# A change to a kernel

A Trainium2 kernel in raw Bass. Each change is traced through the code before it is run; then its result is given, and at the end why.

## The inputs

The reference program's inputs, by name, type and shape:

~~~text
L0_attn_x: float32 [8, 512, 128]
L0_attn_Wqkv: float32 [384, 128]
L0_attn_Wo: float32 [128, 128]
L0_ffn_Wqkv: float32 [6, 128, 3072]
L0_ffn_q_scale: float32 [6, 64]
L0_ffn_k_scale: float32 [6, 64]
L0_ffn_Wo: float32 [6, 1024, 128]
L0_ffn_ln_g: float32 [6, 128]
L0_ffn_ln_b: float32 [6, 128]
L0_ffn_W1: float32 [6, 128, 682]
L0_ffn_b1: float32 [6, 682]
L0_ffn_W2: float32 [6, 341, 128]
L0_ffn_b2: float32 [6, 128]
~~~

## The kernel

This version passes the check below. Parts that the changes do not touch are left out, as marked.

~~~python
from contextlib import ExitStack
import concourse.bass as bass
import numpy as np
from concourse import mybir
F32 = mybir.dt.float32
BF16 = mybir.dt.bfloat16
ALU = mybir.AluOpType
ACT = mybir.ActivationFunctionType
AX = mybir.AxisListType
P = 128
BATCH, SEQ = 8, 512
NBLK = SEQ // P
MASKED = -1e30
MASKED1 = -1e28
H1, DH1 = 16, 8
QUAD = 4
NQ = H1 // QUAD
ITERS = 4
SCALE1 = float(1.0 / DH1 ** 0.5)
UNIT = [P * (u + 1) for u in range(NBLK)]
OFF = [sum(UNIT[:u]) for u in range(NBLK)]
ROW = sum(UNIT)
NU = QUAD * NBLK
VW = DH1 + 1
ACT_SQ = [(t, h) for t in range(ITERS) for pair in (0, 1) for h in (2 * pair, 2 * pair + 1)
          if h % 2 == 1 or (h == 0 and t % 2 == 0)]
DVE_SQ = [(t, h) for t in range(ITERS) for pair in (0, 1) for h in (2 * pair, 2 * pair + 1)
          if (t, h) not in ACT_SQ]
PIECES = [(0, 3), (OFF[2], 3), (OFF[3], 4)]
BLOCKS = [[(0, 0), (1, 0), (1, 1)], [(2, k) for k in range(3)], [(3, k) for k in range(4)]]
NPC = len(PIECES)
DEPTH, H2, DH2, WIN = 6, 16, 64, 32
HALF = DH2 // 2
INNER = H2 * DH2
GRP = 4
NG = H2 // GRP
FFN = 341
FCH = [128, 128, FFN - 256]
QK_SCALE = 8.0
LN_SCALE = float(2.0 ** 36)
NWQ = 3 * GRP * DH2
STEPS = DEPTH * BATCH
NVEC = 13
HIST = STEPS + BATCH
C_ID, C_CM, C_WM, C_BO, C_AV, C_RO = 0, 128, 256, 768, 896, 1024
NCONST = C_RO + 4 * SEQ
def stage1(nc, x, consts, w1qk, w1vo, x1d, hist):
    with ExitStack() as ctx:
        def sb(name, shape, dt=F32):
            return ctx.enter_context(nc.sbuf_tensor(name, shape, dt))
        def ps(name, shape):
            return ctx.enter_context(nc.psum_tensor(name, shape, F32))
        def sem(name):
            return ctx.enter_context(nc.semaphore(name))
# ... lines 55 to 70 left out
        S = sb("S", [P, 2, QUAD, ROW])
        R = sb("R", [P, QUAD, ROW])
        W = sb("W", [P, QUAD, ROW])
        WT = sb("WT", [P, 2, SEQ])
# ... lines 75 to 81 left out
        step = sb("step", [P, 2, NU])
# ... lines 83 to 118 left out
        M_PRO, M_B = 9, 13
        E_PRO, E_B = 9, 12
        LN = 8
        block = ctx.enter_context(nc.Block())
        @block.sync
        def _(sp):
            sp.dma_start(ident[:, :], consts[:, C_ID:C_ID + P]).then_inc(const_in, 16)
            sp.dma_start(cmask[:, :], consts[:, C_CM:C_CM + P]).then_inc(const_in, 16)
            sp.dma_start(wqk[:, :, :, :], w1qk).then_inc(const_in, 16)
            sp.dma_start(wvo[:, :, :], w1vo).then_inc(const_in, 16)
            sp.dma_start(xin[:, :, :], x[0].rearrange("(k p) d -> p k d", p=P)).then_inc(xin_in, 16)
            def tokens(t, i):
                return t[bass.ds(i, 1)].rearrange("a (k p) d -> p (a k) d", p=P)
            def store(b):
                sp.wait_ge(s_x1, b + 1)
                sp.dma_start(tokens(x1d, b - 1), x1[:, :, :]).then_inc(x1_out, 16)
                sp.wait_ge(s_mev, b * E_B + E_PRO + 2)
                sp.dma_start(hist[bass.ds(b - 1, 1)].rearrange("a p n -> (a p) n"), houtT[:, :])\
                  .then_inc(hist_out, 16)
            def sequence(b, last=False):
                first = isinstance(b, int) and b == 0
                if not first:
                    sp.wait_ge(s_x1, b)
                    sp.dma_start(xres[:, :, :], tokens(x, b - 1)).then_inc(xres_in, 16)
                sp.wait_ge(s_ln[0], b * LN + LN)
                if last:
                    sp.sem_inc(xin_in, 16)
                else:
                    sp.dma_start(xin[:, :, :], tokens(x, b + 1)).then_inc(xin_in, 16)
                if not first:
                    store(b)
            sequence(0)
            with sp.Fori(1, BATCH - 1) as b:
                sequence(b)
            sequence(BATCH - 1, last=True)
            sp.wait_ge(s_x1, BATCH)
            sp.dma_start(xres[:, :, :], tokens(x, BATCH - 1)).then_inc(xres_in, 16)
            store(BATCH)
            sp.wait_ge(x1_out, 16 * BATCH + 32)
            sp.wait_ge(hist_out, 16 * BATCH + 32)
        @block.tensor
        def _(pe):
            def m_free(n_ev):
                pe.wait_ge(s_mev, n_ev)
            def turn_h(base):
                pe.wait_ge(s_ln[0], base[1])
                m_free(base[0])
                for k in range(NBLK):
                    mm = pe.transpose(psM[:, k * P:(k + 1) * P], hin[:, k, :], ident[:, :])
                mm.then_inc(s_m, 1)
            def project(which, j, n_ev):
                m_free(n_ev)
                pe.matmul(psM[:, :], wqk[:, which, j, :], hT[:, :], start=True, stop=True).then_inc(s_m, 1)
            def scores(N, j, h):
                for u in range(NBLK):
                    pe.wait_ge(s_evac, N * NU + h * NBLK + u + 1)
                    pe.matmul(psS[:, u, 0:UNIT[u]], qT[32 * h:32 * h + DH1, j, u * P:(u + 1) * P],
                              kT[32 * h:32 * h + DH1, j, 0:UNIT[u]], start=True, stop=True)
                    pe.matmul(psS[:, u, u * P:UNIT[u]], identb[:, :], cmaskb[:, :],
                              start=False, stop=True, skip_group_check=True).then_inc(s_score, 1)
            def turn(N, h, i):
                t = N * QUAD * NPC + h * NPC + i
                if i == 0:
                    pe.wait_ge(s_w, N * QUAD + h + 1)
                pe.wait_ge(s_trev, t + 1)
                c, n = PIECES[i]
                for m in range(n):
                    mm = pe.transpose(psT[:, (h * NPC + i) % 2, m * P:(m + 1) * P],
                                      W[:, h, c + m * P:c + (m + 1) * P], ident[:, :])
                mm.then_inc(s_tr, 1)
            def weigh(N, jprev, h, i):
                t = N * QUAD * NPC + h * NPC + i
                pe.wait_ge(s_trev, t + 3)
                if h == 0 and i == 0:
                    pe.wait_ge(s_attn, N + 1)
                for m, (u, k) in enumerate(BLOCKS[i]):
                    head = jprev * QUAD + h
                    o = (u * QUAD + h) * VW
                    mm = pe.matmul(psO[:, o:o + VW], WT[:, (h * NPC + i) % 2, m * P:(m + 1) * P],
                                   vals[:, k, head, :], start=(k == 0), stop=(k == u))
                mm.then_inc(s_pv, 1)
            def head_out(N, jprev, h):
                for i in range(NPC):
                    turn(N, h, i)
                    if i:
                        weigh(N, jprev, h, i - 1)
                weigh(N, jprev, h, NPC - 1)
            def turn_attn(b):
                pe.wait_ge(s_attn, b * NQ + 2)
                m_free(b * E_B + E_PRO)
                for k in range(NBLK):
                    mm = pe.transpose(psM[:, k * P:(k + 1) * P], attn[:, k, :], ident[:, :])
                mm.then_inc(s_m, 1)
            def out_project(b):
                m_free(b * E_B + E_PRO + 1)
                for k in range(NBLK):
                    mm = pe.matmul(psM[:, k * P:(k + 1) * P], attnT[:, k * P:(k + 1) * P], wvo[:, 1, :],
                                   start=True, stop=True)
                mm.then_inc(s_m, 1)
            def turn_out(b):
                pe.wait_ge(s_ln[1], b * LN + LN)
                for k in range(NBLK):
                    mm = pe.transpose(psM[:, k * P:(k + 1) * P], hout[:, k, :], ident[:, :])
                mm.then_inc(s_m, 1)
            def values(b):
                m_free(b * E_B + E_PRO + 2)
                for k in range(NBLK):
                    mm = pe.matmul(psM[:, k * P:(k + 1) * P], hT[:, k * P:(k + 1) * P], wvo[:, 0, :],
                                   start=True, stop=True)
                mm.then_inc(s_m, 1)
# ... lines 229 to 241 left out
            with pe.Fori(0, BATCH) as b:
                for j in range(NQ):
                    N = b * NQ + j
# ... lines 245 to 282 left out
        def _(act):
            def evac(dst, n):
                act.wait_ge(s_m, n)
                nc.scalar.copy(dst, psM[:, :]).then_inc(s_mev, 1)
            def evac_values(n):
                act.wait_ge(s_m, n)
                nc.scalar.copy(vals[:, :, :, 0:DH1], psM[:, :].rearrange("p (k h d) -> p k h d", k=NBLK, h=H1))\
                    .then_inc(s_mev, 1)
            def evac_out(b):
                act.wait_ge(hist_out, b * 16 + 16)
                evac(houtT[:, :], b * M_B + M_PRO + 3)
            def rstd(which, n):
                act.wait_ge(s_ln[which], n)
                nc.scalar.activation(var[which][:, 1, :], var[which][:, 0, :], ACT.Abs_reciprocal_sqrt,
                                     bias=zero[:, 0:1]).then_inc(s_rs[which], 1)
            def pieces(N, h):
                for i in range(NPC):
                    t = N * QUAD * NPC + h * NPC + i
                    n = PIECES[i][1] * P
                    act.wait_ge(s_tr, t + 1)
                    act.wait_ge(s_pv, t + 1)
                    nc.scalar.copy(WT[:, (h * NPC + i) % 2, 0:n], psT[:, (h * NPC + i) % 2, 0:n])\
                        .then_inc(s_trev, 1)
# ... lines 306 to 312 left out
            with act.Fori(0, BATCH) as b:
                for j in range(NQ):
                    N = b * NQ + j
# ... lines 316 to 368 left out
        def _(pool):
            nc.gpsimd.memset(W[:, :, :], 1.0)
            nc.gpsimd.memset(vals[:, :, :, :], 1.0)
            nc.gpsimd.memset(xres[:, :, :], 1.0)
            nc.gpsimd.memset(zero[:, :], 0.0).then_inc(cleared, 1)
            pool.wait_ge(cleared, 1)
            pool.sem_inc(s_w, QUAD)
            pool.sem_inc(xres_in, 16)
            pool.sem_inc(x1_out, 32)
            pool.sem_inc(hist_out, 32)
            pool.sem_inc(s_evac, NBLK)
            pool.sem_inc(s_trev, 2)
            pool.sem_inc(s_pv, 2)
            pool.sem_inc(s_attn, 1)
            with pool.Fori(0, BATCH * NQ) as N:
                for h in range(QUAD):
                    pool.wait_ge(s_root, (N * (ITERS + 1) + ITERS) * NU + (h + 1) * NBLK)
                    pool.wait_ge(s_tr, N * QUAD * NPC + (h + 1) * NPC)
                    nc.gpsimd.tensor_tensor(W[:, h, :], R[:, h, :], R[:, h, :], ALU.mult).then_inc(s_w, 1)
        @block.vector
        def _(dve):
            def ln_stats(which, src, n):
                s = s_ln[which]
                for k in range(NBLK):
                    ins = nc.vector.bn_stats(out=stat[which][:, k, :], in_=src[:, k, :])
                ins.then_inc(s, 1)
                dve.wait_ge(s, n + 1)
                nc.vector.memset(var[which][:, 1, :], 1.0)
                for k in range(NBLK):
                    ins = nc.vector.bn_aggr(out=mv[which][:, k, :], in_=stat[which][:, k, :])
                ins.then_inc(s, 1)
                dve.wait_ge(s, n + 2)
                nc.vector.tensor_scalar(var[which][:, 0, :], mv[which][:, :, 1], 1e-5, None, ALU.add).then_inc(s, 1)
            def ln_apply(which, src, dst, n, nrs):
                s = s_ln[which]
# ... lines 404 to 417 left out
            def scores_in(N, par, h):
                for u in range(NBLK):
                    c = slice(OFF[u], OFF[u] + UNIT[u])
                    i = h * NBLK + u
                    dve.wait_ge(s_score, N * NU + i + 1)
                    nc.vector.tensor_scalar(S[:, par, h, c], psS[:, u, 0:UNIT[u]], SCALE1, None, ALU.mult,
                                            ALU.max, accum_out=smax[:, par, i:i + 1]).then_inc(s_evac, 1)
            def first_lam(N, par):
                dve.wait_ge(s_evac, N * NU + NU + NBLK)
                nc.vector.tensor_scalar(lam[:, par, :], smax[:, par, :], 1.0, None, ALU.add).then_inc(s_lam0, 1)
            def newton(N, par, t, pair):
                heads = (2 * pair, 2 * pair + 1)
# ... lines 430 to 451 left out
                dve.wait_ge(s_sq2, (n + 1) * 2 * NBLK)
                nc.vector.reciprocal(step[:, 0, c], sum2[:, c]).then_inc(s_step, 1)
                dve.wait_ge(s_step, n * 2 + 1)
                nc.vector.scalar_tensor_tensor(out=step[:, 1, c], in0=sum1[:, c], scalar=-1.0, in1=step[:, 0, c],
                                               op0=ALU.add, op1=ALU.mult).then_inc(s_step, 1)
                dve.wait_ge(s_step, n * 2 + 2)
                nc.vector.tensor_tensor(lam[:, par, c], lam[:, par, c], step[:, 1, c], ALU.add).then_inc(s_lam, 1)
            def quad_out(N, jprev):
                o = psO[:, 0:NBLK * QUAD * VW].rearrange("p (u h v) -> p u h v", u=NBLK, h=QUAD)
                dve.wait_ge(s_pv, N * QUAD * NPC + QUAD * NPC + 2)
                nc.vector.reciprocal(rden[:, :, :], o[:, :, :, DH1]).then_inc(s_rden, 1)
                dve.wait_ge(s_rden, N + 1)
                a = attn[:, :, jprev * QUAD * DH1:(jprev + 1) * QUAD * DH1].rearrange("p u (h d) -> p u h d", h=QUAD)
                nc.vector.tensor_tensor(a, o[:, :, :, 0:DH1],
                                        rden[:, :, :].unsqueeze(3).broadcast_to([P, NBLK, QUAD, DH1]),
                                        ALU.mult).then_inc(s_attn, 1)
            def residual(b):
                dve.wait_ge(s_m, b * M_B + M_PRO + 2)
                dve.wait_ge(xres_in, b * 16 + 16)
                dve.wait_ge(x1_out, b * 16 + 16)
                nc.vector.tensor_tensor(x1[:, :, :], psM[:, :].rearrange("p (k d) -> p k d", k=NBLK),
                                        xres[:, :, :], ALU.add).then_inc(s_x1, 1)
                dve.wait_ge(s_x1, b + 1)
# ... lines 475 to 485 left out
            with dve.Fori(0, BATCH) as b:
                for j in range(NQ):
                    N = b * NQ + j
# ... lines 489 to 510 left out
def stage2(nc, consts, wqkv, wod, w1d, w2d, vecd, hist):
    with ExitStack() as ctx:
        def sb(name, shape, dt=F32):
            return ctx.enter_context(nc.sbuf_tensor(name, shape, dt))
        def ps(name, shape):
            return ctx.enter_context(nc.psum_tensor(name, shape, F32))
        def sem(name):
            return ctx.enter_context(nc.semaphore(name))
        wg = sb("wg", [P, NG, NWQ])
        wo = sb("wo", [P, INNER // P, P])
        w1 = sb("w1", [P, 2 * FFN])
        w2 = sb("w2", [P, 3, P])
        vec = sb("vec", [P, NVEC])
# ... lines 524 to 529 left out
        tab = sb("tab", [P, 2, 2, 2, SEQ])
        xs = sb("xs", [P, SEQ + 1])
        xr = sb("xr", [P, SEQ])
        xm = sb("xm", [P, SEQ + 1])
        sq = sb("sq", [P, 2, 2, SEQ])
        sqs = sb("sqs", [P, 2, SEQ])
        m1 = sb("m1", [P, 2, 2, SEQ])
        m2 = sb("m2", [P, 2, 2, SEQ])
        lnn = sb("lnn", [P, 2, SEQ])
        rn = sb("rn", [P, 2, SEQ])
        nf = sb("nf", [P, 2, 2, SEQ])
        qn = sb("qn", [P, 2, 2, SEQ])
        kn = sb("kn", [P, 2, 2, WIN + SEQ])
        sm = sb("sm", [P, 2, SEQ])
        pr = sb("pr", [P, 2, 2, SEQ])
        mx = sb("mx", [P, 16])
        sums = sb("sums", [P, 16])
        rsum = sb("rsum", [P, 16])
        pT = sb("pT", [P, 2, SEQ])
        v = sb("v", [P, NBLK, INNER])
        vr = sb("vr", [P, NBLK, INNER])
        oT = sb("oT", [P, INNER // P, SEQ])
# ... lines 552 to 565 left out
        vecq_in = sem("vecq_in")
        xs_in = sem("xs_in")
        xr_in = sem("xr_in")
        x_out = sem("x_out")
        q_in = [sem("q_in0"), sem("q_in1")]
        vr_in = [sem("vr_in0"), sem("vr_in1")]
        s_tab = sem("s_tab")
        s_proj = sem("s_proj")
        s_sq = sem("s_sq")
        s_rot = sem("s_rot")
# ... lines 576 to 593 left out
        s_v = sem("s_v")
# ... lines 595 to 610 left out
        held = {e: sem(f"held_{e}") for e in ("pe", "pool", "dve", "sp")}
        block = ctx.enter_context(nc.Block())
        def slot(t, i):
            return t[bass.ds(i, 1)].rearrange("a p n -> (a p) n")
        EVAC = {"mean": (s_xc, 1, 1), "var": (s_lnv, 1, 1), "wo": (s_xm, 1, 1), "out": (s_xo, 1, 2),
# ... lines 616 to 619 left out
        LOOP = ["score0", "norm0", "v0", "v1", "turn0", "weigh0",
                "score1", "norm1", "turn1", "weigh1", "wo",
                "score2", "mean", "norm2", "v2", "v3", "var", "turn2", "weigh2",
                "score3", "norm3", "gate0", "gate1", "up0", "up1", "turn3", "weigh3", "out"]
        TAIL = ["score0", "turn0", "weigh0", "turn1", "weigh1", "wo", "mean", "var",
                "gate0", "gate1", "up0", "up1", "out"]
        assert len(LOOP) % 2 == 0
        def bank(tasks, name):
            return gp[tasks.index(name) % 2]
        @block.sync
        def _(sp):
# ... lines 631 to 634 left out
            def load_early(l):
                it = l * BATCH
                sp.wait_ge(s_tab, l * 8 + 8)
                sp.dma_start(vecq[:, :], slot(vecd, l)[:, 9:13]).then_inc(vecq_in, 16)
                for g in range(NG):
                    sp.wait_ge(s_proj, it * 8 + 2 * g + 2)
                    sp.sem_inc(held["sp"], 1)
                    sp.wait_ge(s_v, it * 4 + (2 if g < 2 else 4))
                    sp.dma_start(wg[:, g, :], slot(wqkv, l)[:, g * NWQ:(g + 1) * NWQ]).then_inc(wg_in[g], 16)
            def load_late(it, l):
                sp.wait_ge(s_xo, it + 2)
                sp.dma_start(wo[:, :, :], wod[bass.ds(l, 1)].rearrange("a p c n -> p (a c) n")).then_inc(late_in, 16)
                sp.dma_start(w1[:, :], slot(w1d, l)).then_inc(late_in, 16)
                sp.dma_start(w2[:, :, :], w2d[bass.ds(l, 1)].rearrange("a p c n -> p (a c) n")).then_inc(late_in, 16)
                sp.dma_start(vec[:, :], slot(vecd, l)).then_inc(late_in, 16)
            def rotated(it, g):
                p = g % 2
                sp.wait_ge(s_nf, it * 8 + 2 * g + 3)
                sp.sem_inc(held["sp"], 1)
                sp.wait_ge(s_sc, it * 4 + g + 1)
                for h in range(GRP):
                    hh, b = h // 2, h % 2
                    for half in range(2):
                        r = 64 * b + 32 * half
                        sp.dma_start(qn[r:r + 32, p, hh, :], nf[32 * h:32 * h + 32, 0, half, :]).then_inc(q_in[p], 16)
                        sp.dma_start(kn[r:r + 32, p, hh, WIN:WIN + SEQ], nf[32 * h:32 * h + 32, 1, half, :])\
                          .then_inc(q_in[p], 16)
            def rolled(it, half):
                c = slice(half * SEQ, (half + 1) * SEQ)
                sp.wait_ge(s_vev, it * 4 + 2 * half + 2)
                sp.dma_start(vr[0:P - WIN, :, c], v[WIN:P, :, c]).then_inc(vr_in[half], 16)
                sp.dma_start(vr[P - WIN:P, 0:NBLK - 1, c], v[0:WIN, 1:NBLK, c]).then_inc(vr_in[half], 16)
                sp.dma_start(vr[P - WIN:P, NBLK - 1, c], v[0:WIN, 0, c]).then_inc(vr_in[half], 16)
            def step(it, late=None):
                sp.wait_ge(x_out, it * 16 + 16)
                sp.wait_ge(s_v, it * 4 + 4)
                sp.wait_ge(s_proj, it * 8 + 8)
                sp.dma_start(xs[0:64, 0:SEQ], slot(hist, it)[0:64, :]).then_inc(xs_in, 16)
                sp.dma_start(xs[64:P, 1:SEQ], slot(hist, it)[64:P, 0:SEQ - 1]).then_inc(xs_in, 16)
                rotated(it, 0)
                rolled(it, 0)
                rotated(it, 1)
                sp.wait_ge(s_xm, it + 1)
                sp.dma_start(xr[:, :], slot(hist, it)).then_inc(xr_in, 16)
                rotated(it, 2)
                rolled(it, 1)
                rotated(it, 3)
                if not (isinstance(it, int) and it == 0):
                    sp.wait_ge(s_xo, it + 2)
                    sp.dma_start(slot(hist, it + (BATCH - 1)), xo[:, :]).then_inc(x_out, 16)
                if late is not None:
                    load_late(it, late)
            load_early(0)
            step(0, 0)
            with sp.Fori(1, BATCH) as b:
                step(b)
            with sp.Fori(1, DEPTH) as l:
                load_early(l)
                step(l * BATCH, l)
                with sp.Fori(1, BATCH) as b:
                    step(l * BATCH + b)
            sp.wait_ge(s_xo, STEPS + 2)
            sp.dma_start(slot(hist, STEPS + BATCH - 1), xo[:, :]).then_inc(x_out, 16)
            sp.wait_ge(x_out, STEPS * 16 + 32)
        @block.tensor
        def _(pe):
            def take(tasks, name, it):
                i = tasks.index(name)
                if i >= 2:
                    s, per, k = EVAC[tasks[i - 2]]
                    pe.wait_ge(s, it * per + k)
                else:
                    s, per, k = EVAC[LOOP[i - 2]]
                    pe.wait_ge(s, it * per + k - per)
                return gp[i % 2]
            def project(it, g, which):
                pe.wait_ge(s_rot, it * 8 + 2 * g + which + 1)
                for half in range(2):
                    c = which * 2 * P + half * P
                    mm = pe.matmul(pj[which][:, half, :], wg[:, g, c:c + P], xs[:, 0:SEQ], start=True, stop=True)
                mm.then_inc(s_proj, 1)
            def norms(it, g, out):
                for which in range(2):
                    pe.wait_ge(s_sqs, it * 8 + 2 * g + which + 3)
                    mm = pe.matmul(out[:, which, :], ones4[:, :], sqs[:, which, :], start=True, stop=True)
                mm.then_inc(s_norm, 1)
            def scores(it, g, out):
                p = (g - 1) % 2
                pe.wait_ge(q_in[p], it * 512 + 256 * (g // 2 + 1))
                pe.sem_inc(held["pe"], 1)
                for k in range(NBLK):
                    for s in range(2):
                        for par in range(2):
                            w = (4 * k + 1 + 2 * s + par) % (SEQ // WIN)
                            for hh in range(2):
                                for b in range(2):
                                    o = 32 * (2 * hh + par)
                                    mm = pe.matmul(out[o:o + 32, b, (2 * k + s) * 64:(2 * k + s + 1) * 64],
                                                   qn[64 * b:64 * b + 64, p, hh, w * WIN:(w + 1) * WIN],
                                                   kn[64 * b:64 * b + 64, p, hh, w * WIN:(w + 2) * WIN],
                                                   start=True, stop=True, tile_position=(64 * b, o))
                mm.then_inc(s_sc, 1)
            def turn(it, g, out):
                pe.wait_ge(s_pr, it * 4 + g + 1)
                for b in range(2):
                    for k in range(NBLK):
                        mm = pe.transpose(out[:, b, k * P:(k + 1) * P], pr[:, g % 2, b, k * P:(k + 1) * P], ident[:, :])
                mm.then_inc(s_pT, 1)
            def weigh(it, g, out):
                pe.wait_ge(s_pTev, it * 4 + g + 1)
                if g % 2 == 0:
                    half = (g + 2) % 4 // 2
                    pe.wait_ge(vr_in[half], it * 48 + (48 if half else 96))
                pe.sem_inc(held["pe"], 1)
                for k in range(NBLK):
                    for par in range(2):
                        src = vr if par else v
                        for hh in range(2):
                            for s in range(2):
                                for b in range(2):
                                    c = (GRP * ((g - 2) % NG) + 2 * hh + b) * DH2
                                    o = (hh * 8 + k * 2 + par) * WIN
                                    r = k * P + (2 * hh + par) * WIN
                                    mm = pe.matmul(out[64 * b:64 * b + 64, s, o:o + WIN],
                                                   src[64 * s:64 * s + 64, k, c:c + DH2],
                                                   pT[64 * s:64 * s + 64, b, r:r + WIN],
                                                   start=True, stop=True, tile_position=(64 * s, 64 * b))
                mm.then_inc(s_pv, 1)
            def values(half, part, out):
                for i in range(2):
                    k = 2 * part + i
                    mm = pe.matmul(out[:, i, :], xs[:, k * P:(k + 1) * P],
                                   wg[:, 2 * half:2 * half + 2, 4 * P:6 * P], start=True, stop=True)
                mm.then_inc(s_v, 1)
            def out_project(it, out):
                pe.wait_ge(s_oT, it * 8 + 6)
                for c in range(INNER // P):
                    mm = pe.matmul(out[:, 0, :], wo[:, c, :], oT[:, c, :], start=(c == 0), stop=(c == INNER // P - 1))
                mm.then_inc(s_wo, 1)
            def average(src, ready, n, out, done):
                pe.wait_ge(ready, n)
                pe.matmul(out[:, 0, :], avg[:, :], src, start=True, stop=True).then_inc(done, 1)
            def hidden(first, chunks, out):
                for i, c in enumerate(chunks):
                    mm = pe.matmul(out[0:FCH[c], i, :], w1[:, first + c * P:first + c * P + FCH[c]], xn[:, :],
                                   start=True, stop=True)
                mm.then_inc(s_w1, 1)
            def ffn(it, tasks):
                pe.wait_ge(s_xn, it + 1)
                for name, first, chunks in (("gate0", FFN, (0, 1)), ("gate1", FFN, (2,)), ("up0", 0, (0, 1)), ("up1", 0, (2,))):
                    hidden(first, chunks, take(tasks, name, it))
            def ffn_out(it, out):
                pe.wait_ge(s_ug, it * 3 + 3)
                for c, n in enumerate(FCH):
                    mm = pe.matmul(out[:, 0, :], w2[0:n, c, :], gl[0:n, c, :], start=(c == 0), stop=(c == 2))
                mm.then_inc(s_w2, 1)
            def step(it, l):
                for g in range(NG):
                    pe.wait_ge(wg_in[g], l * 16 + 16)
                    if g % 2 == 0:
                        pe.wait_ge(wg_in[g + 1], l * 16 + 16)
                    if g == 0:
                        pe.wait_ge(xs_in, it * 32 + 32)
                    project(it, g, 0)
                    project(it, g, 1)
                    scores(it, g, take(LOOP, f"score{g}", it))
                    if g == 2:
                        average(xm[:, 0:SEQ], s_xm, it + 1, take(LOOP, "mean", it), s_mean)
                    norms(it, g, take(LOOP, f"norm{g}", it))
                    if g % 2 == 0:
                        values(g // 2, 0, take(LOOP, f"v{g}", it))
                        values(g // 2, 1, take(LOOP, f"v{g + 1}", it))
                    if g == 2:
                        average(xc2[:, :], s_xc2, it + 1, take(LOOP, "var", it), s_var)
                    if g == 3:
                        ffn(it, LOOP)
                    turn(it, g, take(LOOP, f"turn{g}", it))
                    weigh(it, g, take(LOOP, f"weigh{g}", it))
                    if g == 1:
                        out_project(it, take(LOOP, "wo", it))
                ffn_out(it, take(LOOP, "out", it))
                pe.wait_ge(late_in, l * 64 + 64)
# ... lines 817 to 832 left out
        def _(act):
            def squares(it, g, which):
                act.wait_ge(s_proj, it * 8 + 2 * g + which + 9)
                act.wait_ge(s_sqs, it * 8 + 2 * g + which + 1)
                nc.scalar.activation(sq[:, which, :, :], pj[which][:, :, :], ACT.Square).then_inc(s_sq, 1)
            def inverse_norms(it, g):
                act.wait_ge(s_norm, it * 4 + g + 2)
                nc.scalar.activation(lnn[:, :, :], bank(LOOP, f"norm{g}")[:, :, :], ACT.Ln, scale=LN_SCALE,
                                     bias=cst[:, 0:1]).then_inc(s_lnn, 1)
                act.wait_ge(s_lnn, it * 4 + g + 1)
                act.wait_ge(s_nf, it * 8 + 2 * g + 1)
                nc.scalar.activation(rn[:, :, :], lnn[:, :, :], ACT.Exp, scale=-0.5, bias=cst[:, 2:3]).then_inc(s_rn, 1)
            def values(it, n):
                half, part = n // 2, n % 2
                act.wait_ge(s_v, it * 4 + n + 5)
                act.wait_ge(vr_in[half], it * 48 + 48)
                nc.scalar.copy(v[:, 2 * part:2 * part + 2, half * SEQ:(half + 1) * SEQ], bank(LOOP, f"v{n}")[:, :, :])\
                    .then_inc(s_vev, 1)
            def exponentials(it, g):
                act.wait_ge(s_sub, it * 4 + g + 1)
                act.wait_ge(s_pT, it * 4 + g + 1)
                nc.scalar.activation(pr[:, (g - 1) % 2, :, :], sm[:, :, :], ACT.Exp, scale=QK_SCALE).then_inc(s_exp, 1)
            def turned(it, g, tasks):
                act.wait_ge(s_pT, it * 4 + g + 2)
                act.wait_ge(s_pv, it * 4 + g + 1)
                nc.scalar.copy(pT[:, :, :], bank(tasks, f"turn{g}")[:, :, :]).then_inc(s_pTev, 1)
            def squared_deviation(it):
                act.wait_ge(s_xc, it + 1)
                nc.scalar.activation(xc2[:, :], xc[:, :], ACT.Square).then_inc(s_xc2, 1)
            def inverse_deviation(it, tasks):
                act.wait_ge(s_var, it + 1)
                nc.scalar.activation(lnv[:, :], bank(tasks, "var")[:, 0, :], ACT.Ln, bias=cst[:, 1:2]).then_inc(s_lnv, 1)
                act.wait_ge(s_lnv, it + 1)
                nc.scalar.activation(rstd[:, :], lnv[:, :], ACT.Exp, scale=-0.5).then_inc(s_rstd, 1)
            def gelu(it, tasks):
                for c, n in enumerate(FCH):
                    act.wait_ge(s_w1, it * 4 + 1 + c // 2)
                    act.wait_ge(s_w2, it + 1)
                    nc.scalar.activation(gl[0:n, c, :], bank(tasks, f"gate{c // 2}")[0:n, c % 2, :], ACT.Gelu,
                                         bias=vec[0:n, 6 + c:7 + c]).then_inc(s_gl, 1)
            act.wait_ge(cleared, 2)
            with act.Fori(0, DEPTH) as l:
                with act.Fori(0, BATCH) as b:
                    it = l * BATCH + b
                    nc.scalar.preload_act_table_set("natural_log_exp_and_others")
                    for g in range(NG):
                        squares(it, g, 0)
                        squares(it, g, 1)
                        inverse_norms(it, g)
                        if g == 2:
                            squared_deviation(it)
                        if g % 2 == 0:
                            values(it, g)
                            values(it, g + 1)
                        if g == 2:
                            inverse_deviation(it, LOOP)
                        exponentials(it, g)
                        if g == 3:
                            gelu(it, LOOP)
                        turned(it, g, LOOP)
                    act.wait_ge(late_in, l * 64 + 64)
            it = STEPS
            nc.scalar.preload_act_table_set("natural_log_exp_and_others")
            exponentials(it, 0)
            turned(it, 0, TAIL)
            turned(it, 1, TAIL)
            squared_deviation(it)
            inverse_deviation(it, TAIL)
            gelu(it, TAIL)
        @block.gpsimd
        def _(pool):
            def square_sums(it, g, which):
                pool.wait_ge(s_sq, it * 8 + 2 * g + which + 1)
                pool.wait_ge(s_norm, it * 4 + g + 1)
                nc.gpsimd.tensor_tensor(sqs[:, which, :], sq[:, which, 0, :], sq[:, which, 1, :], ALU.add).then_inc(s_sqs, 1)
            def rotate(it, g, which):
                pool.wait_ge(s_rot, it * 8 + 2 * g + which + 3)
                for half in range(2):
                    ins = nc.gpsimd.tensor_tensor(m1[:, which, half, :], m1[:, which, half, :],
                                                  m2[:, which, 1 - half, :], ALU.add)
                ins.then_inc(s_add, 1)
            def less_max(it, g):
                pool.wait_ge(s_max, it * 4 + g + 1)
                x = sm[:, :, :].rearrange("p b (c j) -> p (b c) j", j=64)
                nc.gpsimd.tensor_tensor(x, x, mx[:, :].unsqueeze(2).broadcast_to([P, 16, 64]), ALU.subtract).then_inc(s_sub, 1)
            def normalise(it, g):
                pool.wait_ge(s_rsum, it * 4 + g + 1)
                x = pr[:, (g - 1) % 2, :, :].rearrange("p b (c j) -> p (b c) j", j=64)
                nc.gpsimd.tensor_tensor(x, x, rsum[:, :].unsqueeze(2).broadcast_to([P, 16, 64]), ALU.mult).then_inc(s_pr, 1)
            def affine(it):
                pool.wait_ge(s_xcr, it + 1)
                pool.sem_inc(held["pool"], 1)
                nc.gpsimd.tensor_scalar(xn[:, :], xc2[:, :], vec[:, 0:1], vec[:, 1:2], ALU.mult, ALU.add).then_inc(s_xn, 1)
            for t in (xm[:, :], xr[:, :], xs[:, :], qn[:, :, :, :], kn[:, :, :, :], pr[:, :, :, :], wo[:, :, :], w1[:, :],
                      w2[:, :, :], vec[:, :]):
                nc.gpsimd.memset(t, 0.0)
            for i, c in enumerate((2.0 ** -63, 1e-5, 0.5 * float(np.log(LN_SCALE)), 0.0)):
                ins = nc.gpsimd.memset(cst[:, i:i + 1], c)
            ins.then_inc(cleared, 1)
            for s, n in ((s_tab, 8), (s_proj, 8), (s_v, 4), (x_out, 32), (xr_in, 16), (q_in[1], 256), (vr_in[0], 48),
                         (vr_in[1], 48), (s_rot, 2), (s_sqs, 2), (s_norm, 1), (s_nf, 1), (s_sc, 1), (s_exp, 1), (s_pr, 1),
                         (s_pT, 1), (s_pv, 1), (s_oT, 2), (s_xo, 1), (s_w2, 1)):
                pool.sem_inc(s, n)
            pool.wait_ge(cleared, 2)
            with pool.Fori(0, DEPTH) as l:
                with pool.Fori(0, BATCH) as b:
                    it = l * BATCH + b
                    for g in range(NG):
                        square_sums(it, g, 0)
                        square_sums(it, g, 1)
                        rotate(it, g, 0)
                        rotate(it, g, 1)
                        less_max(it, g)
                        normalise(it, g)
                        if g == 2:
                            affine(it)
                    pool.wait_ge(late_in, l * 64 + 64)
            less_max(STEPS, 0)
            normalise(STEPS, 0)
            affine(STEPS)
        @block.vector
        def _(dve):
            def tables(l):
                dve.wait_ge(vecq_in, l * 16 + 16)
                for which in range(2):
                    for half in range(2):
                        q = vecq[:, 2 * which + half:2 * which + half + 1]
                        nc.vector.tensor_scalar(tab[:, which, 0, half, :], rope[:, 2 * which, :], q, None, ALU.mult)\
                            .then_inc(s_tab, 1)
                        nc.vector.tensor_scalar(tab[:, which, 1, half, :], rope[:, 2 * which + 1, :], q,
                                                -1.0 if half else 1.0, ALU.mult, ALU.mult).then_inc(s_tab, 1)
                dve.wait_ge(s_tab, l * 8 + 16)
                dve.sem_inc(held["dve"], 1)
            def rotate(it, g, which):
                dve.wait_ge(s_sq, it * 8 + 2 * g + which + 1)
                nc.vector.tensor_tensor(m1[:, which, :, :], pj[which][:, :, :], tab[:, which, 0, :, :], ALU.mult)
                nc.vector.tensor_tensor(m2[:, which, :, :], pj[which][:, :, :], tab[:, which, 1, :, :], ALU.mult)\
                    .then_inc(s_rot, 1)
            def mask(it, g, tasks):
                dve.wait_ge(s_sc, it * 4 + g + 2)
                dve.wait_ge(s_exp, it * 4 + g + 1)
                nc.vector.tensor_tensor(sm[:, :, :], bank(tasks, f"score{g}")[:, :, :],
                                        wmask[:, :].unsqueeze(1).broadcast_to([P, 2, SEQ]), ALU.add).then_inc(s_mask, 1)
                dve.wait_ge(s_mask, it * 4 + g + 1)
                nc.vector.tensor_reduce(mx[:, :], sm[:, :, :].rearrange("p b (c j) -> p (b c) j", j=64), AX.X, ALU.max)\
                    .then_inc(s_max, 1)
            def finish(it, g, which):
                if which == 0:
                    dve.wait_ge(s_rn, it * 4 + g + 1)
                    dve.wait_ge(q_in[(g + 1) % 2], it * 512 + 256 * (g // 2 + 1))
                dve.wait_ge(s_add, it * 8 + 2 * g + which + 1)
                nc.vector.scalar_tensor_tensor(out=nf[:, which, :, :], in0=rn[:, which, :].unsqueeze(1).broadcast_to([P, 2, SEQ]),
                                               scalar=1e12, in1=m1[:, which, :, :], op0=ALU.min, op1=ALU.mult)\
                    .then_inc(s_nf, 1)
            def denominators(it, g):
                dve.wait_ge(s_exp, it * 4 + g + 2)
                nc.vector.tensor_reduce(sums[:, :], pr[:, (g - 1) % 2, :, :].rearrange("p b (c j) -> p (b c) j", j=64),
                                        AX.X, ALU.add).then_inc(s_sum, 1)
                dve.wait_ge(s_sum, it * 4 + g + 1)
                dve.wait_ge(s_pr, it * 4 + g + 1)
                nc.vector.reciprocal(rsum[:, :], sums[:, :]).then_inc(s_rsum, 1)
            def weighted(it, g, tasks):
                dve.wait_ge(s_pv, it * 4 + g + 2)
                if g == 2:
                    dve.wait_ge(s_wo, it + 1)
                c = 2 * ((g - 2) % NG)
                for s in range(2):
                    nc.vector.tensor_copy(oT[:, c:c + 2, :].rearrange("p a (k s j) -> p a k s j", k=NBLK, s=2)[:, :, :, s, :],
                                          bank(tasks, f"weigh{g}")[:, s, :].rearrange("p (a k j) -> p a k j", a=2, k=NBLK))\
                        .then_inc(s_oT, 1)
            def residual(it, tasks):
                dve.wait_ge(s_wo, it + 1)
                dve.wait_ge(xr_in, it * 16 + 16)
                y = bank(tasks, "wo")
                for r, late in ((slice(0, 64), 0), (slice(64, P), 1)):
                    nc.vector.tensor_tensor(xm[r, late + WIN:late + SEQ], y[r, 0, 0:SEQ - WIN], xr[r, WIN:SEQ], ALU.add)
                    ins = nc.vector.tensor_tensor(xm[r, late:late + WIN], y[r, 0, SEQ - WIN:SEQ], xr[r, 0:WIN], ALU.add)
                ins.then_inc(s_xm, 1)
                dve.wait_ge(s_xm, it + 1)
            def centre(it, tasks):
                dve.wait_ge(s_mean, it + 1)
                nc.vector.tensor_tensor(xc[:, :], xm[:, 0:SEQ], bank(tasks, "mean")[:, 0, :], ALU.subtract).then_inc(s_xc, 1)
                dve.wait_ge(s_xc, it + 1)
            def scale(it):
                dve.wait_ge(s_rstd, it + 1)
                nc.vector.tensor_tensor(xc2[:, :], xc[:, :], rstd[:, :], ALU.mult).then_inc(s_xcr, 1)
            def gate(it, tasks):
                for c, n in enumerate(FCH):
                    dve.wait_ge(s_gl, it * 3 + c + 1)
                    dve.wait_ge(s_w1, it * 4 + 3 + c // 2)
                    nc.vector.scalar_tensor_tensor(out=gl[0:n, c, :], in0=bank(tasks, f"up{c // 2}")[0:n, c % 2, :],
                                                   scalar=vec[0:n, 3 + c:4 + c], in1=gl[0:n, c, :],
                                                   op0=ALU.add, op1=ALU.mult).then_inc(s_ug, 1)
            def finished(it, tasks):
                dve.wait_ge(s_w2, it + 2)
                dve.wait_ge(x_out, it * 16 + 16)
                for r, late in ((slice(0, 64), 0), (slice(64, P), 1)):
                    ins = nc.vector.scalar_tensor_tensor(out=xo[r, :], in0=bank(tasks, "out")[r, 0, :], scalar=vec[r, 2:3],
                                                         in1=xm[r, late:late + SEQ], op0=ALU.add, op1=ALU.add)
                ins.then_inc(s_xo, 1)
            for t in (v[:, :, SEQ:INNER], vr[:, :, :], oT[:, :, :]):
# ... lines 1034 to 1037 left out
            with dve.Fori(0, DEPTH) as l:
                tables(l)
                with dve.Fori(0, BATCH) as b:
                    it = l * BATCH + b
                    for g in range(NG):
                        rotate(it, g, 0)
                        rotate(it, g, 1)
                        mask(it, g, LOOP)
                        if g == 2:
                            centre(it, LOOP)
                        finish(it, g, 0)
                        finish(it, g, 1)
                        denominators(it, g)
                        if g == 2:
                            scale(it)
                        if g == 3:
                            gate(it, LOOP)
                        weighted(it, g, LOOP)
                        if g == 1:
                            residual(it, LOOP)
                    finished(it, LOOP)
                    dve.wait_ge(late_in, l * 64 + 64)
            it = STEPS
            mask(it, 0, TAIL)
            denominators(it, 0)
            weighted(it, 0, TAIL)
# ... lines 1064 to 1066 left out
            scale(it)
            gate(it, TAIL)
            finished(it, TAIL)
def stage3(nc, consts, x1d, hist, out):
    with ExitStack() as ctx:
        def sb(name, shape):
            return ctx.enter_context(nc.sbuf_tensor(name, shape, F32))
# ... lines 1074 to 1077 left out
        pt = [ctx.enter_context(nc.psum_tensor(f"pt{i}", [P, SEQ], F32)) for i in range(2)]
        const_in = ctx.enter_context(nc.semaphore("const_in3"))
        loaded = [ctx.enter_context(nc.semaphore(f"loaded{i}")) for i in range(2)]
        turned = ctx.enter_context(nc.semaphore("turned"))
        added = ctx.enter_context(nc.semaphore("added"))
        stored = [ctx.enter_context(nc.semaphore(f"stored{i}")) for i in range(2)]
        block = ctx.enter_context(nc.Block())
        def tokens(t, i):
            return t[bass.ds(i, 1)].rearrange("a (k p) d -> p (a k) d", p=P)
        @block.sync
        def _(sp):
            sp.dma_start(ident[:, :], consts[:, C_ID:C_ID + P]).then_inc(const_in, 16)
            sp.sem_inc(added, 2)
            with sp.Fori(0, BATCH // 2) as c:
                for i in range(2):
                    b = c * 2 + i
                    sp.wait_ge(added, b + 1)
                    sp.dma_start(y[:, i, :], hist[bass.ds(b + STEPS, 1)].rearrange("a p n -> (a p) n")).then_inc(loaded[i], 16)
                    sp.dma_start(x1[:, i, :, :], tokens(x1d, b)).then_inc(loaded[i], 16)
        @block.tensor
        def _(pe):
            pe.wait_ge(const_in, 16)
            with pe.Fori(0, BATCH // 2) as c:
                for i in range(2):
                    b = c * 2 + i
                    pe.wait_ge(loaded[i], c * 32 + 32)
                    pe.wait_ge(added, b + 1)
                    for k in range(NBLK):
                        mm = pe.transpose(pt[i][:, k * P:(k + 1) * P], y[:, i, k * P:(k + 1) * P], ident[:, :])
                    mm.then_inc(turned, 1)
        @block.vector
        def _(dve):
            for i in range(2):
                dve.sem_inc(stored[i], 16)
            with dve.Fori(0, BATCH // 2) as c:
                for i in range(2):
                    b = c * 2 + i
                    dve.wait_ge(turned, b + 1)
                    dve.wait_ge(stored[i], c * 16 + 16)
                    nc.vector.tensor_tensor(o[:, i, :, :], pt[i][:, :].rearrange("p (k d) -> p k d", k=NBLK),
                                            x1[:, i, :, :], ALU.add).then_inc(added, 1)
        @block.scalar
        def _(act):
            with act.Fori(0, BATCH // 2) as c:
                for i in range(2):
                    b = c * 2 + i
                    act.wait_ge(added, b + 3)
                    act.dma_start(tokens(out, b), o[:, i, :, :]).then_inc(stored[i], 16)
            for i in range(2):
                act.wait_ge(stored[i], BATCH // 2 * 16 + 16)
def _constants():
# ... lines 1129 to 1138 left out
    m = np.tile(m[:, None, :], (1, 2 * NBLK, 1))
# ... lines 1140 to 1144 left out
    half = np.arange(0, DH2, 2, dtype=f)
# ... lines 1146 to 1152 left out
    for r, a in enumerate((cos * scale, sin * scale, cos * (f(1.0) / scale), sin * (f(1.0) / scale))):
        c[:, C_RO + r * SEQ:C_RO + (r + 1) * SEQ] = np.tile(a.T.astype(f), (P // HALF, 1))
    return c
def _layouts(w):
    a = {}
    W = w["L0_attn_Wqkv"].reshape(3, H1, DH1, P)
# ... lines 1159 to 1177 left out
    for i, n in enumerate(("q_scale", "k_scale")):
        s = w["L0_ffn_" + n].reshape(DEPTH, 2, HALF)
        vec[:, :, 9 + 2 * i:11 + 2 * i] = np.tile(s.transpose(0, 2, 1), (1, P // HALF, 1))
    a["vecd"] = vec
    return a
def kernel(**inputs):
# ... lines 1184 to 1189 left out
    t = {k: nc.dram_tensor(k, a.shape, F32, kind="ExternalInput").ap() for k, a in arrays.items()}
    out = nc.dram_tensor("out", (BATCH, SEQ, P), F32, kind="ExternalOutput").ap()
    x1d = nc.dram_tensor("x1d", (BATCH, SEQ, P), F32, kind="Internal").ap()
    hist = nc.dram_tensor("hist", (HIST, P, SEQ), F32, kind="Internal").ap()
# ... lines 1194 to 1199 left out
~~~

## The check

Each version is built for the chip and then run in the instruction-level simulator with its race detector on. The run must end, and the outputs must be finite and agree with the reference within bounds. A version can fail by a data race, a semaphore race, a deadlock, NaN or inf, wrong values, a read of memory that it has not written, or a refusal by the build. The simulator fills memory that was never written with NaN and refuses most reads of bytes that still belong to an earlier tile.

## Change 1, to the kernel above

~~~diff
--- before.py
+++ after.py
@@ -538,8 +538,7 @@
         lnn = sb("lnn", [P, 2, SEQ])
         rn = sb("rn", [P, 2, SEQ])
         nf = sb("nf", [P, 2, 2, SEQ])
-        qn = sb("qn", [P, 2, 2, SEQ])
-        kn = sb("kn", [P, 2, 2, WIN + SEQ])
+        qkn = sb("qkn", [P, 2, 2, 2, WIN + SEQ])
         sm = sb("sm", [P, 2, SEQ])
         pr = sb("pr", [P, 2, 2, SEQ])
         mx = sb("mx", [P, 16])
@@ -656,8 +655,7 @@
                     hh, b = h // 2, h % 2
                     for half in range(2):
                         r = 64 * b + 32 * half
-                        sp.dma_start(qn[r:r + 32, p, hh, :], nf[32 * h:32 * h + 32, 0, half, :]).then_inc(q_in[p], 16)
-                        sp.dma_start(kn[r:r + 32, p, hh, WIN:WIN + SEQ], nf[32 * h:32 * h + 32, 1, half, :])\
+                        sp.dma_start(qkn[r:r + 32, p, hh, :, WIN:WIN + SEQ], nf[32 * h:32 * h + 32, :, half, :])\
                           .then_inc(q_in[p], 16)
             def rolled(it, half):
                 c = slice(half * SEQ, (half + 1) * SEQ)
@@ -665,25 +663,32 @@
                 sp.dma_start(vr[0:P - WIN, :, c], v[WIN:P, :, c]).then_inc(vr_in[half], 16)
                 sp.dma_start(vr[P - WIN:P, 0:NBLK - 1, c], v[0:WIN, 1:NBLK, c]).then_inc(vr_in[half], 16)
                 sp.dma_start(vr[P - WIN:P, NBLK - 1, c], v[0:WIN, 0, c]).then_inc(vr_in[half], 16)
-            def step(it, late=None):
-                sp.wait_ge(x_out, it * 16 + 16)
-                sp.wait_ge(s_v, it * 4 + 4)
-                sp.wait_ge(s_proj, it * 8 + 8)
+            def load_xs(it, read):
+                sp.wait_ge(x_out, it * 16)
+                sp.sem_inc(held["sp"], 1)
+                sp.wait_ge(s_proj, read)
+                sp.sem_inc(held["sp"], 1)
                 sp.dma_start(xs[0:64, 0:SEQ], slot(hist, it)[0:64, :]).then_inc(xs_in, 16)
                 sp.dma_start(xs[64:P, 1:SEQ], slot(hist, it)[64:P, 0:SEQ - 1]).then_inc(xs_in, 16)
+            def step(it, late=None):
                 rotated(it, 0)
                 rolled(it, 0)
                 rotated(it, 1)
                 sp.wait_ge(s_xm, it + 1)
+                sp.sem_inc(held["sp"], 1)
                 sp.dma_start(xr[:, :], slot(hist, it)).then_inc(xr_in, 16)
                 rotated(it, 2)
                 rolled(it, 1)
+                sp.wait_ge(s_v, it * 4 + 8)
+                load_xs(it + 1, it * 8 + 16)
                 rotated(it, 3)
                 if not (isinstance(it, int) and it == 0):
                     sp.wait_ge(s_xo, it + 2)
                     sp.dma_start(slot(hist, it + (BATCH - 1)), xo[:, :]).then_inc(x_out, 16)
                 if late is not None:
                     load_late(it, late)
+            sp.dma_start(xs[0:64, 0:SEQ], hist[0, 0:64, :]).then_inc(xs_in, 16)
+            sp.dma_start(xs[64:P, 1:SEQ], hist[0, 64:P, 0:SEQ - 1]).then_inc(xs_in, 16)
             load_early(0)
             step(0, 0)
             with sp.Fori(1, BATCH) as b:
@@ -696,6 +701,7 @@
             sp.wait_ge(s_xo, STEPS + 2)
             sp.dma_start(slot(hist, STEPS + BATCH - 1), xo[:, :]).then_inc(x_out, 16)
             sp.wait_ge(x_out, STEPS * 16 + 32)
+            sp.wait_ge(xs_in, STEPS * 32 + 32)
         @block.tensor
         def _(pe):
             def take(tasks, name, it):
@@ -720,7 +726,7 @@
                 mm.then_inc(s_norm, 1)
             def scores(it, g, out):
                 p = (g - 1) % 2
-                pe.wait_ge(q_in[p], it * 512 + 256 * (g // 2 + 1))
+                pe.wait_ge(q_in[p], it * 256 + 128 * (g // 2 + 1))
                 pe.sem_inc(held["pe"], 1)
                 for k in range(NBLK):
                     for s in range(2):
@@ -730,8 +736,8 @@
                                 for b in range(2):
                                     o = 32 * (2 * hh + par)
                                     mm = pe.matmul(out[o:o + 32, b, (2 * k + s) * 64:(2 * k + s + 1) * 64],
-                                                   qn[64 * b:64 * b + 64, p, hh, w * WIN:(w + 1) * WIN],
-                                                   kn[64 * b:64 * b + 64, p, hh, w * WIN:(w + 2) * WIN],
+                                                   qkn[64 * b:64 * b + 64, p, hh, 0, (w + 1) * WIN:(w + 2) * WIN],
+                                                   qkn[64 * b:64 * b + 64, p, hh, 1, w * WIN:(w + 2) * WIN],
                                                    start=True, stop=True, tile_position=(64 * b, o))
                 mm.then_inc(s_sc, 1)
             def turn(it, g, out):
@@ -886,10 +892,10 @@
                             values(it, g + 1)
                         if g == 2:
                             inverse_deviation(it, LOOP)
-                        exponentials(it, g)
                         if g == 3:
                             gelu(it, LOOP)
                         turned(it, g, LOOP)
+                        exponentials(it, g)
                     act.wait_ge(late_in, l * 64 + 64)
             it = STEPS
             nc.scalar.preload_act_table_set("natural_log_exp_and_others")
@@ -923,13 +929,13 @@
                 pool.wait_ge(s_xcr, it + 1)
                 pool.sem_inc(held["pool"], 1)
                 nc.gpsimd.tensor_scalar(xn[:, :], xc2[:, :], vec[:, 0:1], vec[:, 1:2], ALU.mult, ALU.add).then_inc(s_xn, 1)
-            for t in (xm[:, :], xr[:, :], xs[:, :], qn[:, :, :, :], kn[:, :, :, :], pr[:, :, :, :], wo[:, :, :], w1[:, :],
+            for t in (xm[:, :], xr[:, :], xs[:, :], qkn[:, :, :, :, :], pr[:, :, :, :], wo[:, :, :], w1[:, :],
                       w2[:, :, :], vec[:, :]):
                 nc.gpsimd.memset(t, 0.0)
             for i, c in enumerate((2.0 ** -63, 1e-5, 0.5 * float(np.log(LN_SCALE)), 0.0)):
                 ins = nc.gpsimd.memset(cst[:, i:i + 1], c)
             ins.then_inc(cleared, 1)
-            for s, n in ((s_tab, 8), (s_proj, 8), (s_v, 4), (x_out, 32), (xr_in, 16), (q_in[1], 256), (vr_in[0], 48),
+            for s, n in ((s_tab, 8), (s_proj, 8), (s_v, 4), (x_out, 32), (xr_in, 16), (q_in[1], 128), (vr_in[0], 48),
                          (vr_in[1], 48), (s_rot, 2), (s_sqs, 2), (s_norm, 1), (s_nf, 1), (s_sc, 1), (s_exp, 1), (s_pr, 1),
                          (s_pT, 1), (s_pv, 1), (s_oT, 2), (s_xo, 1), (s_w2, 1)):
                 pool.sem_inc(s, n)
@@ -979,7 +985,7 @@
             def finish(it, g, which):
                 if which == 0:
                     dve.wait_ge(s_rn, it * 4 + g + 1)
-                    dve.wait_ge(q_in[(g + 1) % 2], it * 512 + 256 * (g // 2 + 1))
+                    dve.wait_ge(q_in[(g + 1) % 2], it * 256 + 128 * (g // 2 + 1))
                 dve.wait_ge(s_add, it * 8 + 2 * g + which + 1)
                 nc.vector.scalar_tensor_tensor(out=nf[:, which, :, :], in0=rn[:, which, :].unsqueeze(1).broadcast_to([P, 2, SEQ]),
                                                scalar=1e12, in1=m1[:, which, :, :], op0=ALU.min, op1=ALU.mult)\
@@ -1047,11 +1053,11 @@
                             centre(it, LOOP)
                         finish(it, g, 0)
                         finish(it, g, 1)
+                        if g == 3:
+                            gate(it, LOOP)
                         denominators(it, g)
                         if g == 2:
                             scale(it)
-                        if g == 3:
-                            gate(it, LOOP)
                         weighted(it, g, LOOP)
                         if g == 1:
                             residual(it, LOOP)
~~~

### Trace

1. The hunks in order.
 - `qn`, `kn` become `qkn` [P,2,2,2,WIN+SEQ].
 - `rotated`: two DMAs per (head, half) become one; `q_in[p]`.
 - `load_xs(it, read)` replaces the head of `step`. It is called for `it + 1` between `rolled(it, 1)` and `rotated(it, 3)`. A `held` increment is added before the `xr` load. Two `xs` DMAs go ahead of `load_early(0)`.
 - A final wait on `xs_in`.
 - PE `scores`: new `q_in` count and `qkn` slices.
 - ACT: `exponentials` moves behind `gelu` and `turned`.
 - Pool: memset of `qkn`; `q_in[1]` starts at 128.
 - DVE: `finish` count; `gate` moves ahead of `denominators`.

2. `qkn` layout. Source `nf[32*h:32*h+32, :, half, :]` is [32, 2, 512] and destination `qkn[r:r+32, p, hh, :, WIN:WIN+SEQ]` is [32, 2, 512]. Index 0 is q and index 1 is k, as in the old pair. q now starts at column 32, so window w is `(w+1)*WIN:(w+2)*WIN`; w=15 gives 512:544, the row's end. k keeps `w*WIN:(w+2)*WIN`, with columns 0:32 zeroed by Pool's memset. Partition starts 0/64 match `tile_position=(64*b, o)`. Bytes per partition: 8192+8704=16896 before, 17408 after. The growth is 512, and the total cannot be formed.

3. `q_in` counts. One `rotated` is 8 DMAs, 128. Each parity gets two per iteration, 256. At it=0: g=0 uses p=1 and wants 128, the initial value. g=1 uses p=0 and wants 128, after `rotated(0,0)`. g=2 uses p=1 and wants 256 = 128+128. g=3 uses p=0 and wants 256. At it=1, g=0: p=1 wants 384 = 128+256, after `rotated(0,3)`. Could later DMAs fill an earlier count? The next `rotated` of that parity follows `s_sc` and `s_nf`, both behind the wait that needs the full count. Each awaited value is the whole sum issued, so no partial count passes. `finish` uses the same numbers and protects `nf`.

4. WAR on `qkn`. `rotated(it,g)` waits `s_sc` >= it*4+g+1. With initial 1, that is `scores(it,g-1)`, which read parity (g-2)%2 = g%2. Closed by that wait.

5. `xs` reuse. `load_xs(it+1, it*8+16)` follows `sp.wait_ge(s_v, it * 4 + 8)`. `s_v` starts at 4 and gains 4 per step, so all values of `it` are done. `s_proj` starts at 8 and gains 8, so it*8+16 is the projection (it,3,1). These are all the readers of `xs` in step `it`. The Trainium skill's tensor engine page states that matmuls complete in program order, so the increment on the last one of a pair covers the earlier one. No reader is left.

6. Does the weaker `x_out` wait suffice? Inside `load_xs(it+1)` it is (it+1)*16. Stores begin in step 1, one per step, so before the store of step `it` the total is 32+16*(it-1) = 16*it+16. That is exactly the awaited value: all earlier stores landed. it=0: 32 >= 16. it=2: one store, 48 against 48. it=47: 768 against 768. Slot it+1 >= 8 is stored in step it-6, which is covered; slot 8 is read at it=7 and stored in step 1. The old form with +16 would have waited on a store not yet issued.

7. Ends of the `xs` stream. The last trip loads slot 48 of HIST=56, stored in step 41: written and in bounds. Loads are 49 pairs, 1568 = 48*32+32, the final wait. PE waits `xs_in` it*32+32; pair it+1 is not issued until `s_proj` shows PE past it, so the count is never mixed.

8. First `xs` DMAs. They used to follow `x_out`, `s_v` and `s_proj`; now only the four SP lines left out at 631-634 precede them. Pool runs `nc.gpsimd.memset` over `xs`, so is the memset ordered before the DMA? The old waits were met by `pool.sem_inc` issued between `ins.then_inc(cleared, 1)` and `pool.wait_ge(cleared, 2)`. The Trainium skill's PSUM page says a sequencer instruction waits only for dispatch of earlier engine work, so those increments did not show completion. Stage 1 waits on `cleared` before its increments; here ACT and Pool wait `cleared` 2 themselves. The old first `xs` load, which passed, is thus consistent with SP having its own `cleared` wait in the unseen lines, which would also order the new loads. This cannot be confirmed from print. It stays the open risk, a B if absent.

9. Other effects of the removed waits. `rotated(it,0)` still waits `s_nf` and `s_sc`. `rolled(it,0)` waits `s_vev`, from ACT copies behind PE's `values(it)`, which follow `weigh(it-1,3)`: the old `vr` readers are done. `xr` reads slot `it`, whose store landed before `load_xs(it)`. `load_early(l)` waits on `s_v` and `s_proj` of the previous step, already met; PE cannot start the new layer before `wg_in` reaches l*16+16.

10. Deadlock at the moved load. SP now waits for projection (it,3) before `rotated(it,3)`. PE reaches it after `scores(it,2)` (needs `rotated(it,1)`, issued earlier) and `weigh(it,2)` (needs `vr_in[0]` at it*48+96, from `rolled(it,0)`, issued earlier). Its `s_rot` wait is it*8+8 = 2 plus `rotate(it,2,*)`. None needs `rotated(it,3)` or the next `xs`.

11. `exponentials` after `turned`. `turned(it,g)` waits `turn(it,g)`, which waits `s_pr` it*4+g+1: with initial 1, `normalise(it,g-1)`, an earlier group. Bank turns: turn0 needs v0; turn1 needs `mask(it,1)`, which needs `exponentials(it,0)`; turn2 needs v3. All are earlier on ACT, or need only earlier ACT work. norm1 needs `weighted(it,0)`, behind `exponentials(it,0)`, ahead of ACT's `inverse_norms(it,1)`. At g=2, `scale` follows `exponentials(it,2)` and `affine` follows it; ffn comes only at g=3. No cycle.

12. g=3 with `gate` first. PE runs ffn then turn3, whose bank needs up0 drained by `gate`. `turned(3)` precedes `exponentials(3)`, so `gate` after `denominators(3)` would have formed a cycle; the DVE move removes it. `gate` waits only on `s_gl` and `s_w1`; gelu needs `s_w1` and the previous `s_w2`; `s_xn` comes from group 2. `turn(it,3)` wants `s_pr` it*4+4, `normalise(it,2)`. It proceeds.

13. Buffers under the new order. `exponentials(it,g)` writes `pr[(g-1)%2]`, last read by `turn(it,g-1)`, covered by `s_pT` it*4+g+1. `turn(it,g)` reads the other half. `sm` is guarded by `s_exp` in `mask`; `pT` by `s_pv`. Exp now follows Gelu; the skill's activation page says a compiler pass loads a table before each activation that needs one. The tail keeps its old order, and its `exponentials(STEPS,0)` waits `s_pT` STEPS*4+1, already reached.

14. Weighing. Counts, layout, cycles and reuse all close. The riskiest new access is the early `xs` load of the next step, closed by `sp.wait_ge(s_proj, read)` with the `s_v` wait before it. The one doubt left is the very first `xs` DMA against Pool's memset, resting on unprinted SP lines; no printed line shows a failure. The forecast is a pass.

Verdict before the run: it passes the check (chance of passing: 71 in 100).

### Result

The version passed the check.

## Why change 1 passed

A near version deadlocked:

~~~text
DeadlockException: Deadlock detected!
simulate(): machine quiescent with 7 timeline(s) still parked — deadlock:
  Core 0: DVE waits for ACT, ACT waits for PE, PE waits for DVE.
  The program has branches, so an instruction said to be still to come may never run.
  Core 0: DVE is stuck at I-7896 (TensorReduce, kernel.py:994): s_exp (Sem159) is 4 and must be >= 5. ACT I-7402 (Activation, kernel.py:859) adds 1 on each pass of its loop, and ACT is stuck in that loop at I-7504; 4 more instructions would add to it.
[cut]
~~~

From that version to this one:

~~~diff
--- before.py
+++ after.py
@@ -676,4 +676,5 @@
                 rotated(it, 1)
                 sp.wait_ge(s_xm, it + 1)
+                sp.sem_inc(held["sp"], 1)
                 sp.dma_start(xr[:, :], slot(hist, it)).then_inc(xr_in, 16)
                 rotated(it, 2)
@@ -1053,9 +1054,9 @@
                         finish(it, g, 0)
                         finish(it, g, 1)
+                        if g == 3:
+                            gate(it, LOOP)
                         denominators(it, g)
                         if g == 2:
                             scale(it)
-                        if g == 3:
-                            gate(it, LOOP)
                         weighted(it, g, LOOP)
                         if g == 1:
~~~

The easiest place to break was group 3, because `exponentials(it, g)` now runs after `turned(it, g, LOOP)` on ACT. In `LOOP`, `turn3` is entry 25 and uses the bank of entry 23, `up0`, so `take` makes PE wait for that bank's reader. The reader is `gate`, on DVE; the `EVAC` entry itself is not printed.

This version calls `gate(it, LOOP)` before `denominators(it, g)`. `gate` needs only `s_gl` and `s_w1`, which do not depend on `exponentials(it, 3)`, so PE gets the bank, `turn3` runs, `turned` runs, and `exponentials(it, 3)` follows.

The near version had `gate` after `denominators`. Its message shows DVE at the TensorReduce with `s_exp` at 4, needing 5. Pool's initial 1 plus groups 0, 1 and 2 of `it` = 0 make 4, and `denominators(0, 3)` waits for 0*4+3+2 = 5. ACT, likely in `turned(0, 3)`, waits for PE; PE, likely in `take` for `turn3`, waits for DVE's `gate`. That is the printed cycle of DVE, ACT and PE.

The deciding rule comes from the code and the message: each engine takes its waits in program order, so a wait must not stand ahead of the work that its own increment needs.

On a chip. No chip run of this version is shown, and a pass in the simulator leaves that open.

The trace in hindsight. Step 12 decided it: it named the cycle of `gate` behind `denominators(3)` and the DVE move that removes it, and the near run shows that cycle. Recounted and sound: 128 per `rotated`, 384 at `it` = 1, 768 against 768, 1568 for the last wait, 17408 bytes. Step 8 rested on unprinted SP lines for the first `xs` load against Pool's memset; the pass settles that the detector saw no race there, while the ordering line stays unprinted. Step 12 also used the unprinted `EVAC` entry for `up0`, which the message bears out.

To carry over. When a call moves behind another on one engine, follow what the overtaken call waits for through the other engines' program order, including the reader that frees a shared PSUM bank, and check that no wait for the moved call stands ahead of that reader.
